# A change to a kernel

A Trainium2 kernel in raw Bass. Each change is traced through the code before it is run; then its result is given, and at the end why.

## The inputs

The reference program's inputs, by name, type and shape:

~~~text
x: float32 [8, 100, 512]
ctx_2048: float32 [8, 361, 512]
mask_BxSxS2_ff0: float32 [8, 100, 361]
L0_xattn_decay: float32 []
L0_xattn_W_in: float32 [512, 512]
L0_xattn_b_in: float32 [512]
L0_xattn_W_out: float32 [512, 512]
L0_xattn_b_out: float32 [512]
L0_xattn_gamma: float32 [512]
L0_xattn_beta: float32 [512]
L0_ffn_w1: float32 [2048, 512]
L0_ffn_w2: float32 [512, 2048]
L0_ffn_gamma: float32 [512]
L1_xattn_wq: float32 [512, 512]
L1_xattn_bq: float32 [512]
L1_xattn_wk: float32 [512, 512]
L1_xattn_bk: float32 [512]
L1_xattn_wv: float32 [512, 512]
L1_xattn_bv: float32 [512]
L1_xattn_wo: float32 [512, 512]
L1_xattn_bo: float32 [512]
L1_ffn_gate_w: float32 [8, 512]
L1_ffn_gate_b: float32 [8]
L1_ffn_bias: float32 [8]
L1_ffn_w1: float32 [8, 352, 512]
L1_ffn_b1: float32 [8, 352]
L1_ffn_w2: float32 [8, 512, 352]
L1_ffn_b2: float32 [8, 512]
~~~

## The kernel

This version passes the check below. Parts that the changes do not touch are left out, as marked.

~~~python
from contextlib import ExitStack
import concourse.bass as bass
from concourse import mybir
ALU = mybir.AluOpType
ACT = mybir.ActivationFunctionType
AX = mybir.AxisListType
F32 = mybir.dt.float32
F32R = mybir.dt.float32r
BF16 = mybir.dt.bfloat16
FP8 = mybir.dt.float8e4
I32 = mybir.dt.int32
B, S, D = 8, 100, 512
T = 361
P = 128
KC = D // P
NT = 3
TC = -(-T // NT)
TP = 364
HEADS, HD = 16, 32
HPC = P // HD
VW = HEADS * HD
FF = 2048
FC = FF // P
NW = 4
WP = D * FF // P // NW
E, EH = 8, 352
EC = P
EHP = 3 * EC
TOPK = 2
NBLK = (B * S * TOPK + E * (P - 1)) // P
ZW = D + E + 8
C_TOK = D + E
LN_EPS, RMS_EPS = 1e-5, 1e-6
MAGIC = 1.5 * 2.0 ** 23
QMAX = 127.0
def block_kernel(nc, x, ctxT, mask, decay, win, b_in, wout, b_out, gamma0, beta0, w1, w2, gammaf,
                 wq, bq, wk, bk, wv, bv, wo, bo, gate_w, gate_b, gate_bias, ew1, eb1, ew2, out):
    with ExitStack() as whole:
        def sb(stack, name, shape, dt=F32):
            return stack.enter_context(nc.sbuf_tensor(name, shape, dt))
        sems = {}
        def sem(name):
            if name not in sems:
                sems[name] = whole.enter_context(nc.semaphore(name))
            return sems[name]
# ... lines 46 to 49 left out
        def after(count):
            return count + 1
        summ_dram = nc.dram_tensor("summary_rows", [B, D], F32, kind="Internal").ap()
        slots_in = nc.dram_tensor("slots_in", [NBLK * P, ZW], F32, kind="Internal").ap()
        sums_out = nc.dram_tensor("sums_out", [B * S + P, D], F32, kind="Internal").ap()
        swo_dram = nc.dram_tensor("wo_scales", [D], F32, kind="Internal").ap()
        CT = sb(whole, "CT", [P, B, KC * TP])
        VS = sb(whole, "VS", [P, B * NT * VW])
        XR = sb(whole, "XR", [P, B, D])
        ident = sb(whole, "ident", [P, P])
        identb = sb(whole, "identb", [P, P], BF16)
        ones = sb(whole, "ones", [P, P])
        before = sb(whole, "before", [P, P])
        zeros = sb(whole, "zeros", [P, ZW // 2])
        cols = sb(whole, "cols", [P, 48])
        ps = whole.enter_context(nc.psum_tensor("ps", [P, 8, 512], F32))
        def vs(b):
            return VS[:, bass.ds(b * (NT * VW), NT * VW)]
        a = ExitStack()
        wkH, wkL = sb(a, "wkH", [P, KC, D], F32R), sb(a, "wkL", [P, KC, D], F32R)
# ... lines 70 to 97 left out
        def stage(i):
            at = 2 * NT * VW + (i % NW) * WP
            return VS[:, at:at + WP]
        bb = ExitStack()
        staging = ExitStack()
        wst = sb(staging, "wst", [P, 2, KC, D])
        wstb = sb(staging, "wstb", [P, 2, KC, D], BF16)
        qn = sb(bb, "qn", [P, 2, KC, S])
        maskS = sb(bb, "maskS", [P, 2, T + 1])
        sN = sb(bb, "sN", [P, HPC, TP])
        pE = sb(bb, "pE", [P, HPC, NT * TC + 1])
        pT = sb(bb, "pT", [P, 2 * KC, NT, S])
        sums, oTs = sb(bb, "sums", [P, 2, HEADS]), sb(bb, "oTs", [P, KC, S])
        nmx = sb(bb, "nmx", [P, HEADS])
        oN = sb(bb, "oN", [P, D])
        oQb = sb(bb, "oQb", [P, D], BF16)
        oQT = sb(bb, "oQT", [P, KC, S], BF16)
        g2 = sb(bb, "g2", [P, D])
        xq2b = sb(bb, "xq2b", [P, D], BF16)
        xq2T = sb(bb, "xq2T", [P, KC, S], BF16)
        xbo = sb(bb, "xbo", [P, D])
        y2 = sb(bb, "y2", [P, D])
        sxB = sb(bb, "sxB", [P, S])
        t1 = sb(bb, "qt", [P, KC, S])
        swqB, bqB = sb(bb, "swqB", [P, KC, S]), sb(bb, "bqB", [P, KC, S])
        bvB, boB, swoB = sb(bb, "bvB", [P, D]), sb(bb, "boB", [P, D]), sb(bb, "swoB", [P, D])
        wqT = sb(bb, "wqT", [P, 2, KC, D], BF16)
        wsm = sb(bb, "wsm", [P, 4, 2, KC])
        bqS = sb(bb, "bqS", [P, KC])
        st6b, mvb = sb(bb, "st6b", [P, 6]), sb(bb, "mvb", [P, 2])
        tb = sb(bb, "tb", [P, 24])
        rinv = sb(bb, "rinv", [P, HEADS])
        bb.close()
        staging.close()
        cc = ExitStack()
        z, zT = sb(cc, "z", [P, B, ZW]), sb(cc, "zT", [P, 2, KC, S])
        st6c, mvc = sb(cc, "st6c", [P, B, 6]), sb(cc, "mvc", [P, B, 2])
        rsc = sb(cc, "rsc", [P, 2, B])
        gwT, gbB = sb(cc, "gwT", [P, KC, E]), sb(cc, "gbB", [P, 2, E])
        sc, sc2, cand = (sb(cc, n_, [P, B, E]) for n_ in ("sc", "sc2", "cand"))
        hot = sb(cc, "hot", [P, 3, B, E])
        best = sb(cc, "best", [P, 2, B])
        first_ = sb(cc, "first", [P, 2, B])
        iot = sb(cc, "iot", [P, B, E])
        gate = sb(cc, "gate", [P, 4, B])
# ... lines 143 to 154 left out
        C_MAGIC, C_NMAGIC, C_HALF, C_DEC, C_K, C_SUM = 0, 1, 2, 3, 4, 5
        C_EXP = 6
        def batches(eng, body):
            body(0, 0, 0, True, False)
            with eng.Fori(0, B // 2 - 1) as it:
                body(it * 2 + 1, 1, it, False, False)
                body(it * 2 + 2, 0, it + 1, False, False)
            body(B - 1, 1, B // 2 - 1, False, True)
        def passes(eng, body):
            with eng.Fori(0, B - 1) as b:
                body(b, False)
            body(B - 1, True)
        def blocks(body):
            for s in range(NBLK + 1):
                body(s, s % 2, s // 2)
        def started(s):
            return s > 0
        def within(s, ahead):
            return s + ahead < NBLK
        def block_expert(engine, s):
            return nc.values_load(blk_x[0:1, bass.ds(s, 1)], engines=[engine], min_val=0, max_val=E - 1,
                                  skip_runtime_bounds_check_because="it is a count held to E - 1 when made")
        def chain(eng, name, per):
            class Chain:
                def turn(self, t):
                    self.base, self.k = t * per, 0
                def __call__(self, ins, by_itself=False):
                    self.k += 1
                    ins.then_inc(sem(name), 1)
                    if by_itself:
                        alone(eng, (name, self.base + self.k))
                    else:
                        eng.wait_ge(sem(name), self.base + self.k)
                def end(self):
                    assert self.k == per, (name, self.k)
            return Chain()
        TURN = 2
        def groups_mixed(groups):
            return groups + 2
        def behind(b, i, first):
            if i >= 0:
                return b, i
            return None if first else (b - 1, i + HEADS)
        def read_by_heads(eng, b):
            for r in range(HPC):
                eng.wait_ge(sem(f"score{r}"), after((b + 1) * KC))
        def alone(eng, *waits):
            for name, v in waits:
                eng.wait_ge(sem(name), v)
            eng.sem_inc(sem("gone_on"), 1)
        block = whole.enter_context(nc.Block())
        @block.sync
        def _(sp):
# ... lines 208 to 230 left out
            for i in range(NBLK // 4):
                sp.dma_start(slots_in[i * 4 * P:(i + 1) * 4 * P].rearrange("(p r) (q c) -> p (r q) c", r=4, q=2),
                             zeros[:].unsqueeze(1).to_broadcast([P, 8, ZW // 2])).then_inc(sem("slots_zero"), 16)
            sp.wait_ge(sem("summ_ready"), 1)
            sp.dma_start(summ_dram, summ).then_inc(sem("scratch_out"), 16)
# ... lines 236 to 252 left out
            def expert_loads(b, j, more):
                if more:
                    sp.wait_ge(sem("mask_used"), b + 1)
                    sp.dma_start(maskS[0:S, j, 0:T], mask[b + 2]).then_inc(sem(f"mask_in{j}"), 16)
                read_by_heads(sp, b)
                sp.dma_start(CT[:, b, 0:KC * EH], ew1[b]).then_inc(sem("experts_in"), 16)
                sp.wait_ge(sem("mixed"), groups_mixed((b + 1) * KC))
                sp.dma_start(vs(b)[0:EC, 0:3 * D], ew2[b]).then_inc(sem("experts_in"), 16)
            with sp.Fori(0, B // 2 - 1) as it:
# ... lines 262 to 272 left out
            def load_block(s):
                sp.dma_start(xin[:, s % 2], slots_in[s * P:(s + 1) * P]).then_inc(sem(f"x_in{s % 2}"), 16)
# ... lines 275 to 284 left out
        def _(g):
            n = [0]
            def step(ins):
                n[0] += 1
                ins.then_inc(sem("pool_setup"), 1)
                g.wait_ge(sem("pool_setup"), n[0])
# ... lines 291 to 300 left out
            def rsqrt(dst, src, tmp, eps, tag, count, width=1):
                g.tensor_scalar(tmp, src, eps, None, ALU.add).then_inc(sem(tag + "_t"), 1)
                g.wait_ge(sem(tag + "_t"), count)
                half = cols[0:S, C_HALF:C_HALF + 1]
                half = half if width == 1 else half.to_broadcast([S, width])
                return g.tensor_tensor(dst, tmp, half, ALU.pow)
            g.wait_ge(sem("mv_all"), B)
            rsqrt(rs0[0:S, :], mv0[0:S, :, 1], rs0[0:S, :], LN_EPS, "rs_all", 1, B).then_inc(sem("rs_all"), 1)
            def norms(b):
# ... lines 310 to 321 left out
                g.tensor_tensor(tk[0:S, 7:8], tk[0:S, 3:4], tk[0:S, 6:7], ALU.mult).then_inc(sem("uscale"), 1)
            def body(b, last):
                alone(g, ("h_round", b + 1), ("t2", after(b * 2)))
                g.tensor_scalar(hq[0:S, FF // 2:], h[0:S, FF // 2:], -MAGIC, 1.0, ALU.add, ALU.mult)\
                 .then_inc(sem("hq1"), 1)
                if not last:
                    norms(b + 1)
            g.wait_ge(sem("vec_in"), 64)
# ... lines 330 to 333 left out
            g.wait_ge(sem("a_done"), 4)
            for i in range(HPC):
                g.memset(pE[0:S, i, T:NT * TC + 1], 0.0).then_inc(sem("pool_setup"), 1)
            def rstd_b(b):
                alone(g, ("mvB", b + 1))
                rsqrt(tb[0:S, 1:2], mvb[0:S, 1:2], tb[0:S, 0:1], LN_EPS, "rsB_t", b + 1).then_inc(sem("rsB"), 1)
            def norm_x(b):
                alone(g, ("rsB", b + 1), ("xq2b", b))
                g.tensor_scalar(g2[0:S], XR[0:S, b, :], mvb[0:S, 0:1], tb[0:S, 1:2], ALU.subtract, ALU.mult)\
                 .then_inc(sem("normed"), 1)
            def scale_q(b, j):
                g.wait_ge(sem("q_taken"), b + 1)
                g.tensor_tensor(t1[:], t1[:], swqB[:], ALU.mult).then_inc(sem("q_scaled"), 1)
                g.wait_ge(sem("q_scaled"), b + 1)
                g.tensor_tensor(qn[:, j], t1[:], bqB[:], ALU.add).then_inc(sem("q_ready"), 1)
            def with_bo(b):
                g.wait_ge(sem("x3"), after(b))
                g.tensor_tensor(xbo[0:S], XR[0:S, b, :], boB[0:S], ALU.add).then_inc(sem("xbo"), 1)
            def add_bv(b):
                g.wait_ge(sem("o_norm"), after(b + 1))
                g.tensor_tensor(oN[0:S], oN[0:S], bvB[0:S], ALU.add).then_inc(sem("o_biased"), 1)
            def x_out(b):
                g.wait_ge(sem("y2"), b + 1)
                g.wait_ge(sem("xbo"), b + 1)
                g.tensor_tensor(XR[0:S, b, :], y2[0:S], xbo[0:S], ALU.add).then_inc(sem("x3"), 1)
            def body(b, j, u, first, last):
                if not last:
                    rstd_b(b + 1)
                    norm_x(b + 1)
                if not first:
                    with_bo(b - 1)
                    add_bv(b - 1)
                if not last:
                    scale_q(b + 1, 1 - j)
                if not first:
                    x_out(b - 1)
            rstd_b(0)
            norm_x(0)
            scale_q(0, 0)
            g.wait_ge(sem("bvo_in"), 48)
            for b in range(B):
                body(b, b % 2, b // 2, b == 0, b == B - 1)
            with_bo(B - 1)
            add_bv(B - 1)
            x_out(B - 1)
            g.wait_ge(sem("x3"), after(B))
            g.tensor_copy(cols[:, 20:21], cols[:, 1:2]).then_inc(sem("b_done"), 1)
            g.wait_ge(sem("b_done"), 4)
            g.iota(iot[:], [[0, B], [1, E]], base=0, channel_multiplier=0, allow_small_or_imprecise_dtypes=True)\
             .then_inc(sem("c_setup"), 1)
            g.iota(blk_no[:], [[1, NBLK], [0, E]], base=0, channel_multiplier=0, allow_small_or_imprecise_dtypes=True)\
             .then_inc(sem("c_setup"), 1)
            for j in range(2):
                g.memset(hs[:, j, EH:EH + 1], 1.0).then_inc(sem("c_setup"), 1)
                g.memset(hs[:, j, EH + 1:EHP], 0.0).then_inc(sem("c_setup"), 1)
            g.iota(z[0:S, :, C_TOK:ZW], [[S, B], [0, ZW - C_TOK]], base=1, channel_multiplier=1,
# ... lines 390 to 410 left out
        def _(act):
            act.wait_ge(sem("biases_in"), 48)
            act.activation(cols[:, C_EXP:C_EXP + 1], cols[:, C_DEC:C_DEC + 1], ACT.Exp, scale=-1.0)\
               .then_inc(sem("decay_exp"), 1)
            act.wait_ge(sem("stage_in0"), 16)
            act.copy(wkH[:].rearrange("p k n -> p (k n)"), stage(0)).then_inc(sem("wkvH"), 1)
            act.wait_ge(sem("stage_in1"), 16)
            act.copy(wvH[:].rearrange("p k n -> p (k n)"), stage(1)).then_inc(sem("wkvH"), 1)
            act.wait_ge(sem("consts"), 1)
            def high_context(b):
                act.copy(cxH[:].rearrange("p k t -> p (k t)"), CT[:, b, :]).then_inc(sem("cxH"), 1)
            for w in range(2):
                for c in range(NW):
                    slot = (2 + c) % NW
                    act.wait_ge(sem(f"stage_in{slot}"), 16 * (w + 1 + (slot < 2)))
                    if w + c:
                        act.wait_ge(sem("abs_sum"), NW * w + c)
                    act.activation(hq[:, 0:WP], stage(slot), ACT.Abs, accum_out=asum[:, w, c:c + 1])\
                       .then_inc(sem("abs_sum"), 1)
                if w == 1:
# ... lines 431 to 434 left out
                for c in range(NW):
                    act.activation(stage(2 + c), stage(2 + c), ACT.Identity, bias=cols[:, C_MAGIC:C_MAGIC + 1],
                                   scale=wsc[:, w, 2:3]).then_inc(sem("w_round"), 1)
            def body(b, last):
                for m in range(KC):
                    if m == KC - 1:
                        act.wait_ge(sem("t1"), after(b + 1))
                        act.copy(xqT[:].rearrange("p k s -> p (k s)"), ps[:, 6, 0:KC * S // 2].bitcast(BF16))\
                           .then_inc(sem("xqT"), 1)
                    alone(act, ("k_mm", b * KC + m + 1))
                    act.activation(CT[:, b, m * TP:(m + 1) * TP], ps[:, m % 2, 0:TP], ACT.Identity,
                                   bias=biases[:, 1, m:m + 1]).then_inc(sem("k_copied"), 1)
                act.wait_ge(sem("dq1"), b + 1)
                act.wait_ge(sem("hq0"), after(b))
                act.wait_ge(sem("hq1"), after(b))
                for m in range(4):
                    act.wait_ge(sem("g1"), after(b * 4 + m + 1))
                    act.activation(h[0:S, m * 512:(m + 1) * 512], ps[0:S, 2 + m, :], ACT.Gelu,
                                   scale=tk[0:S, 12:13]).then_inc(sem("gelu"), 1)
                for half in range(2):
                    act.wait_ge(sem("t2"), after(b * 2 + 1 + half))
                    act.copy(hqT[:, half * 8:half * 8 + 8, :].rearrange("p k s -> p (k s)"),
                             ps[:, 6 + half, 0:4 * S].bitcast(BF16)).then_inc(sem("hqT0"), 1)
                if not last:
                    alone(act, ("v_mm", after((b + 1) * NT)))
                    high_context(b + 1)
            passes(act, body)
            act.wait_ge(sem("hqT0"), after(2 * B))
            act.copy(cols[:, 21:22], cols[:, 0:1]).then_inc(sem("a_done"), 1)
            act.wait_ge(sem("a_done"), 4)
            act.wait_ge(sem("wscale"), 2)
            for w in range(2):
                for j in range(KC):
                    act.activation(wst[:, w, j, :], wst[:, w, j, :], ACT.Identity, bias=cols[:, C_MAGIC:C_MAGIC + 1],
                                   scale=wsm[:, 2, w, j:j + 1]).then_inc(sem("wq_round"), 1)
            for i in range(0, 8, 2):
                act.wait_ge(sem("wq_t"), i + 1)
                act.copy(wqT[:, i // KC, i % KC, :], ps[:, i, 0:D // 2].bitcast(BF16)).then_inc(sem("wqT_act"), 1)
            def turned_x(b):
                act.wait_ge(sem("xq2_t"), b + 1)
                act.copy(xq2T[:].rearrange("p k s -> p (k s)"), ps[:, 7, 0:KC * S // 2].bitcast(BF16))\
                   .then_inc(sem("xq2T"), 1)
            def turned_o(b):
                act.wait_ge(sem("oq_t"), b + 1)
                act.copy(oQT[:].rearrange("p k s -> p (k s)"), ps[:, 7, 0:KC * S // 2].bitcast(BF16))\
                   .then_inc(sem("oQT"), 1)
            def copy_turned(bt, ht):
                r, n = ht % 2, bt * 8 + ht // 2
                act.wait_ge(sem(f"p_turned{r}"), after(n + 1))
                act.wait_ge(sem("mixed"), groups_mixed(bt * KC + ht // HPC - 1))
                act.copy(pT[0:TC, ht % (2 * HPC)].rearrange("p c s -> p (c s)"), ps[0:TC, 4 + r, 0:NT * S])\
                   .then_inc(sem(f"p_copied{r}"), 1)
            def body(b, j, u, first, last):
                for h_ in range(HEADS):
                    g, q = h_ // HPC, h_ % HPC
                    act.wait_ge(sem(f"masked{q}"), after(b * KC + g + 1))
                    if not (first and g == 0):
                        act.wait_ge(sem(f"p_turned{h_ % 2}"), after(b * 8 + h_ // 2 - 1))
                    act.activation(pE[0:S, q, 0:T], sN[0:S, q, 0:T], ACT.Exp, scale=-1.0, bias=nmx[0:S, h_:h_ + 1],
                                   accum_out=sums[0:S, j, h_:h_ + 1]).then_inc(sem(f"exp{q}"), 1)
                    at_turn = behind(b, h_ - TURN, first)
                    if at_turn:
                        copy_turned(*at_turn)
                    if h_ == 6 and not last:
                        turned_x(b + 1)
                    if h_ == 2 and not first:
                        rows_out(b - 1)
                    if h_ == 11 and not first:
                        turned_o(b - 1)
            def rows_out(b):
                act.wait_ge(sem("mixed"), groups_mixed((b + 1) * KC))
                act.wait_ge(sem("o_back"), after(b))
                act.copy(oTs[:].rearrange("p k s -> p (k s)"), ps[:, 6, 0:KC * S]).then_inc(sem("oT_out"), 1)
            act.wait_ge(sem("wq_t"), 8)
            turned_x(0)
            batches(act, body)
            for ht in range(HEADS - TURN, HEADS):
                copy_turned(B - 1, ht)
            rows_out(B - 1)
            turned_o(B - 1)
            act.wait_ge(sem("oQT"), after(B))
            act.copy(cols[:, 21:22], cols[:, 1:2]).then_inc(sem("b_done"), 1)
            act.wait_ge(sem("b_done"), 4)
            for b in range(B):
                act.wait_ge(sem("z_t"), b + 1)
                act.copy(zT[:, b % 2].rearrange("p k s -> p (k s)"), ps[:, b % 2, 0:KC * S]).then_inc(sem("zT"), 1)
            act.wait_ge(sem("gap"), 1)
            act.activation(gate[0:S, 1], gate[0:S, 0], ACT.Exp).then_inc(sem("gap_exp"), 1)
            def step(s, j, u):
                if started(s):
                    act.wait_ge(sem("h_turned"), s)
                    act.copy(hTe[0:EC, 1 - j].rearrange("p c s -> p (c s)"), ps[0:EC, 5 - j, 0:3 * P])\
                       .then_inc(sem("hT"), 1)
                if within(s, 0):
                    act.wait_ge(sem("h_biased"), s + 1)
                    act.activation(hs[:, j, 0:EH], hb[:, j], ACT.Silu).then_inc(sem("h_act"), 1)
                if started(s):
                    act.wait_ge(sem("y_mm"), s)
                    if s > 2:
                        act.wait_ge(sem(f"y_out{1 - j}"), 16 * ((s - 1) // 2))
                    act.wait_ge(sem("x_taken"), s)
                    act.activation(yb[:, 1 - j], ps[:, 7 - j, :], ACT.Copy, scale=share[:, s - 1:s])\
                       .then_inc(sem("y_copied"), 1)
            act.wait_ge(sem("c_setup"), 8)
            blocks(step)
        @block.tensor
        def _(pe):
            for name in credited:
                pe.sem_inc(sem(name), 1)
            pe.sem_inc(sem("mixed"), 2)
            pe.wait_ge(sem("consts"), 1)
            def weight_total(w):
                pe.wait_ge(sem("abs_sum"), NW * (w + 1))
                pe.matmul(ps[:, 5, w * NW:(w + 1) * NW], ones[:, :], asum[:, w, :], start=True, stop=True)\
                  .then_inc(sem("pe_once"), 1)
            pe.wait_ge(sem("kvw"), KC * B)
# ... lines 551 to 564 left out
            def keys(b, m):
                if m < 2:
                    pe.wait_ge(sem("v_copied"), after(b * NT))
                else:
                    pe.wait_ge(sem("k_copied"), after(b * KC + m - 1))
# ... lines 570 to 576 left out
            def values(b, c):
                if c < 2:
                    pe.wait_ge(sem("k_copied"), after(b * KC + c + 3))
                else:
                    pe.wait_ge(sem("v_copied"), after(b * NT + 1))
                n = 0
                for cx, wt in ((cxH, wvH), (cxH, wvL), (cxL, wvH)):
                    for k in range(KC):
                        mm = pe.matmul(ps[0:TC, c % 2, :], cx[:, k, c * TC:(c + 1) * TC], wt[:, k, :],
                                       start=(n == 0), stop=(n == 3 * KC - 1))
                        n += 1
                mm.then_inc(sem("v_mm"), 1)
            def body(b, last):
                pe.wait_ge(sem("cxL"), b + 1)
                for m in range(KC - 1):
                    keys(b, m)
                pe.wait_ge(sem("xqb"), b + 1)
                pe.wait_ge(sem("hqT0"), after(b * 2))
                for k in range(KC):
                    mm = pe.transpose(ps[:, 6, k * S // 2:(k + 1) * S // 2].bitcast(BF16), xqb[0:S, k * P:(k + 1) * P],
                                      identb[0:S, 0:S])
                mm.then_inc(sem("t1"), 1)
                keys(b, KC - 1)
                alone(pe, ("xqT", b + 1), ("ternary", NW), ("gelu", after(b * 4)))
                for m in range(4):
                    for k in range(KC):
                        mm = pe.matmul(ps[0:S, 2 + m, :], xqT[:, k, :], w1q[:, k * FF + m * 512:k * FF + (m + 1) * 512],
                                       start=(k == 0), stop=(k == KC - 1))
                    mm.then_inc(sem("g1"), 1)
                values(b, 0)
                values(b, 1)
                pe.wait_ge(sem("hq0"), after(b + 1))
                pe.wait_ge(sem("hq1"), after(b + 1))
                pe.wait_ge(sem("x2"), after(b))
                for half in range(2):
                    for k in range(8):
                        mm = pe.transpose(ps[:, 6 + half, k * S // 2:(k + 1) * S // 2].bitcast(BF16),
                                          hq[0:S, (half * 8 + k) * P:(half * 8 + k + 1) * P], identb[0:S, 0:S])
                    mm.then_inc(sem("t2"), 1)
                values(b, 2)
                alone(pe, ("hqT0", after(b * 2 + 2)), ("ternary", 2 * NW))
                for k in range(FC):
                    mm = pe.matmul(ps[0:S, 7, :], hqT[:, k, :], w2q[:, k * D:(k + 1) * D],
                                   start=(k == 0), stop=(k == FC - 1))
                mm.then_inc(sem("g2"), 1)
            passes(pe, body)
            pe.wait_ge(sem("x2"), after(B))
            pe.matmul(ps[:, 0, 0:1], ones[:, :], ones[:, 0:1], start=True, stop=True).then_inc(sem("a_done"), 1)
            pe.wait_ge(sem("a_done"), 4)
            for i in range(8):
# ... lines 627 to 634 left out
            def turn_rows(src, name, b):
                for k in range(KC):
                    mm = pe.transpose(ps[:, 7, k * S // 2:(k + 1) * S // 2].bitcast(BF16), src[0:S, k * P:(k + 1) * P],
                                      identb[0:S, 0:S])
                mm.then_inc(sem(name), 1)
            def queries(b):
                pe.wait_ge(sem("xq2T"), b + 1)
                pe.transpose(ps[:, 7, KC * S:(KC + 1) * S], tb[0:S, 4:5].to_broadcast([S, P]), ident[0:S, 0:S])
                for m in range(KC):
                    for k in range(KC):
                        mm = pe.matmul(ps[:, 7, m * S:(m + 1) * S], wqT[:, 0, k, m * P:(m + 1) * P], xq2T[:, k, :],
                                       start=(k == 0), stop=(k == KC - 1))
                mm.then_inc(sem("q_mm"), 1)
            def out_rows(b):
                pe.wait_ge(sem("oQT"), after(b + 1))
                for k in range(KC):
                    mm = pe.matmul(ps[0:S, 7, :], oQT[:, k, :], wqT[:, 1, k, :], start=(k == 0), stop=(k == KC - 1))
                mm.then_inc(sem("wo_mm"), 1)
            def scores(b, g):
                if g == 0:
                    pe.wait_ge(sem("q_ready"), b + 1)
                for r in range(HPC):
                    pe.wait_ge(sem(f"masked{r}"), after(b * KC + g))
                for r in range(HPC):
                    at = slice(r * HD, (r + 1) * HD)
                    pe.matmul(ps[0:S, r, 0:T], qn[at, b % 2, g, :], CT[at, b, g * TP:g * TP + T], start=True, stop=True)\
                      .then_inc(sem(f"score{r}"), 1)
            def turn_head(b, h_):
                r, n = h_ % 2, b * 8 + h_ // 2
                pe.wait_ge(sem(f"exp{h_ % HPC}"), after(b * KC + h_ // HPC + 1))
                pe.wait_ge(sem(f"p_copied{r}"), after(n))
                for c in range(NT):
                    mm = pe.transpose(ps[0:TC, 4 + r, c * S:(c + 1) * S], pE[0:S, h_ % HPC, c * TC:(c + 1) * TC],
                                      ident[0:S, 0:S])
                mm.then_inc(sem(f"p_turned{r}"), 1)
            def mix_group(b, g):
                for r in range(2):
                    pe.wait_ge(sem(f"p_copied{r}"), after(b * 8 + 2 * g + 2))
                if g == 0:
                    pe.wait_ge(sem("oT_out"), after(b))
                for c in range(NT):
                    for r in range(HPC):
                        at = c * VW + (g * HPC + r) * HD
                        mm = pe.matmul(ps[r * HD:(r + 1) * HD, 6, g * S:(g + 1) * S], vs(b)[0:TC, at:at + HD],
                                       pT[0:TC, (g * HPC + r) % (2 * HPC), c, :], start=(c == 0), stop=(c == NT - 1))
                mm.then_inc(sem("mixed"), 1)
            def rows_back(b):
                pe.wait_ge(sem("oT_out"), after(b + 1))
                pe.wait_ge(sem("x3"), after(b))
                for k in range(KC):
                    mm = pe.transpose(ps[0:S, 7, k * P:(k + 1) * P], oTs[:, k, :], ident[:, :])
                mm.then_inc(sem("o_back"), 1)
            def body(b):
                for h_ in range(HEADS):
                    g = h_ // HPC
                    if h_ % HPC == 0:
                        if g < KC - 1:
                            scores(b, g + 1)
                        elif b < B - 1:
                            scores(b + 1, 0)
                    turn_head(b, h_)
                    if h_ % HPC == 1 and b * KC + g:
                        mix_group(*divmod(b * KC + g - 1, KC))
                    if h_ == 2 and b:
                        rows_back(b - 1)
                    if h_ == 5 and b < B - 1:
                        pe.wait_ge(sem("xq2b"), b + 2)
                        pe.wait_ge(sem("o_norm"), after(b))
                        turn_rows(xq2b, "xq2_t", b + 1)
                    if h_ == 7 and b < B - 1:
                        queries(b + 1)
                    if h_ == 10 and b:
                        pe.wait_ge(sem("oQb"), after(b))
                        if b < B - 1:
                            pe.wait_ge(sem("q_taken"), b + 2)
                        turn_rows(oQb, "oq_t", b - 1)
                    if h_ == 11 and b:
                        out_rows(b - 1)
            pe.wait_ge(sem("xq2b"), 1)
# ... lines 714 to 723 left out
            pe.wait_ge(sem("x3"), after(B))
            pe.matmul(ps[:, 0, 0:1], ones[:, :], ones[:, 0:1], start=True, stop=True).then_inc(sem("b_done"), 1)
            pe.wait_ge(sem("b_done"), 4)
            pe.wait_ge(sem("experts_in"), 32 * E)
            pe.wait_ge(sem("c_in"), 64)
            for b in range(B + 1):
                if b < B:
                    pe.wait_ge(sem("z"), b + 1)
                    for k in range(KC):
                        mm = pe.transpose(ps[:, b % 2, k * S:(k + 1) * S], z[0:S, b, k * P:(k + 1) * P],
                                          ident[0:S, 0:S])
                    mm.then_inc(sem("z_t"), 1)
                if b:
# ... lines 737 to 744 left out
            for d in range(1, B):
                pe.matmul(ps[0:S, 3, d * E:B * E], ones[0:S, 0:S], both[:, 0:(B - d) * E],
                          start=False, stop=(d == B - 1))
            for b in range(B):
                mm = pe.matmul(ps[:, 4, 0:E], ones[0:S, :], both[:, b * E:(b + 1) * E], start=(b == 0), stop=(b == B - 1))
            mm.then_inc(sem("counts"), 1)
            def turn_x(s, j, u):
                pe.wait_ge(sem(f"x_in{j}"), u * 16 + 16)
                for k in range(KC):
                    mm = pe.transpose(ps[:, j, k * P:(k + 1) * P], xin[:, j, k * P:(k + 1) * P], ident[:, :])
                mm.then_inc(sem("x_turned"), 1)
            def step(s, j, u):
                if within(s, 0):
                    e = block_expert(mybir.EngineType.PE, s)
                    pe.wait_ge(sem("xT"), s + 1)
                    for k in range(KC):
                        mm = pe.matmul(ps[:, 2 + j, 0:EH], xT[:, j, k, :], CT[:, e, k * EH:(k + 1) * EH],
                                       start=(k == 0), stop=(k == KC - 1))
                    mm.then_inc(sem("h_mm"), 1)
                if started(s):
                    pe.wait_ge(sem("h_act"), s)
                    for c in range(3):
                        mm = pe.transpose(ps[0:EC, 5 - j, c * P:(c + 1) * P], hs[:, 1 - j, c * EC:(c + 1) * EC], ident[:, :])
                    mm.then_inc(sem("h_turned"), 1)
                if within(s, 1):
                    turn_x(s + 1, 1 - j, u + j)
                if started(s):
                    e = block_expert(mybir.EngineType.PE, s - 1)
                    pe.wait_ge(sem("hT"), s)
                    for c in range(3):
                        mm = pe.matmul(ps[:, 7 - j, :], hTe[0:EC, 1 - j, c, :], vs(e)[0:EC, c * D:(c + 1) * D],
                                       start=(c == 0), stop=(c == 2))
                    mm.then_inc(sem("y_mm"), 1)
# ... lines 778 to 781 left out
        def _(dve):
# ... lines 783 to 800 left out
            for b in range(B):
                dve.wait_ge(sem(f"ctx_in{b}"), 16)
                for k in range(KC):
# ... lines 804 to 806 left out
                    dve.tensor_tensor_reduce(out=junk[i % 3], in0=CT[:, b, k * TP:k * TP + T], in1=cw[:, 0:T],
                                             scale=1.0, scalar=0.0, op0=ALU.mult, op1=ALU.add,
                                             accum_out=kvw[:, k, b:b + 1]).then_inc(sem("kvw"), 1)
            def w_scale(w):
                dve.wait_ge(sem("pe_once"), 2 * w + 2)
                ch(dve.tensor_reduce(wsc[:, w, 0:1], ps[:, 5, w * NW:(w + 1) * NW], AX.X, ALU.add))
                ch(dve.tensor_scalar(wsc[:, w, 1:2], wsc[:, w, 0:1], 1.0 / (D * FF), 1e-5, ALU.mult, ALU.max))
                dve.reciprocal(wsc[:, w, 2:3], wsc[:, w, 1:2]).then_inc(sem("w_scale"), 1)
            def ternary(w):
                dst = (w1q, w2q)[w]
                for c in range(NW):
                    dve.wait_ge(sem("w_round"), NW * w + c + 1)
                    ch(dve.tensor_scalar(stage(2 + c), stage(2 + c), MAGIC - 1.0, MAGIC + 1.0, ALU.max, ALU.min))
                    dve.tensor_scalar(dst[:, c * WP:(c + 1) * WP], stage(2 + c), MAGIC, None, ALU.subtract,
                                      saturate=False).then_inc(sem("ternary"), 1)
            dve.wait_ge(sem("pe_once"), 1)
            dve.tensor_tensor(xm[:], ps[:, 7, 0:KC * B].rearrange("p (k b) -> p k b", k=KC),
                              biases[:, 2, :].unsqueeze(2).to_broadcast([P, KC, B]), ALU.add).then_inc(sem("xm"), 1)
            w_scale(0)
            ternary(0)
# ... lines 827 to 833 left out
            def low_context(b):
                dve.wait_ge(sem("cxH"), b + 1)
                dve.tensor_tensor(cxL[:].rearrange("p k t -> p (k t)"), CT[:, b, :],
                                  cxH[:].rearrange("p k t -> p (k t)").bitcast(F32), ALU.subtract)\
                   .then_inc(sem("cxL"), 1)
# ... lines 839 to 860 left out
            def ffn_rows(b):
# ... lines 862 to 878 left out
                chr_.end()
            def body(b, last):
                ch.turn(b)
                xr = XR[0:S, b, :]
                dve.wait_ge(sem("gelu"), after(b * 4))
                dve.tensor_scalar(tk[0:S, 12:13], tk[0:S, 9:10], wsc[0:S, 0, 1:2], 1.0 / QMAX, ALU.mult, ALU.mult)\
                   .then_inc(sem("dq1"), 1)
                for m in range(4):
                    dve.wait_ge(sem("gelu"), after(b * 4 + m + 1))
                    ins = dve.tensor_reduce(tk[0:S, 14 + m:15 + m], h[0:S, m * 512:(m + 1) * 512], AX.X, ALU.max,
                                            apply_absolute_value=True)
                ch(ins)
                ch(dve.tensor_reduce(tk[0:S, 18:19], tk[0:S, 14:18], AX.X, ALU.max))
                ch(dve.tensor_scalar(tk[0:S, 19:20], tk[0:S, 18:19], 1e-5, None, ALU.max))
                ch(dve.reciprocal(tk[0:S, 20:21], tk[0:S, 19:20]))
                ch(dve.tensor_scalar(tk[0:S, 21:22], tk[0:S, 20:21], QMAX, None, ALU.mult))
                dve.tensor_scalar(h[0:S, FF // 2:], h[0:S, FF // 2:], tk[0:S, 21:22], MAGIC, ALU.mult, ALU.add)\
                   .then_inc(sem("h_round"), 1)
                ch(dve.tensor_scalar(h[0:S, 0:FF // 2], h[0:S, 0:FF // 2], tk[0:S, 21:22], MAGIC, ALU.mult, ALU.add))
                dve.wait_ge(sem("t2"), after(b * 2))
                dve.tensor_scalar(hq[0:S, 0:FF // 2], h[0:S, 0:FF // 2], MAGIC, None, ALU.subtract)\
                   .then_inc(sem("hq0"), 1)
                for c in range(NT):
                    if c == NT - 1 and not last:
                        rows(b + 1)
                    dve.wait_ge(sem("v_mm"), after(b * NT + c + 1))
                    dve.tensor_copy(vs(b)[0:TC, c * VW:(c + 1) * VW], ps[0:TC, c % 2, :]).then_inc(sem("v_copied"), 1)
                if not last:
                    low_context(b + 1)
                ch(dve.tensor_scalar(tk[0:S, 22:23], tk[0:S, 19:20], wsc[0:S, 1, 1:2], 1.0 / QMAX, ALU.mult, ALU.mult))
                if not last:
                    ffn_rows(b + 1)
                dve.wait_ge(sem("g2"), after(b + 1))
                dve.scalar_tensor_tensor(out=xr, in0=ps[0:S, 7, :], scalar=tk[0:S, 22:23], in1=xr,
                                         op0=ALU.mult, op1=ALU.add).then_inc(sem("x2"), 1)
                ch.end()
            rows(0)
            ffn_rows(0)
# ... lines 917 to 928 left out
            dve.wait_ge(sem("wscale"), 1)
            dve.reciprocal(wsm[:, 2], wsm[:, 1]).then_inc(sem("wscale"), 1)
            dve.wait_ge(sem("wqo_in"), 48)
            inv = float(HD) ** -0.5
            for m in range(KC):
                dve.tensor_scalar(swqB[:, m, :], ones[:, 0:S], wsm[:, 1, 0, m:m + 1], inv, ALU.mult, ALU.mult)
                ch(dve.tensor_scalar(bqB[:, m, :], ones[:, 0:S], bqS[:, m:m + 1], inv, ALU.mult, ALU.mult))
            for i in range(8):
                dve.wait_ge(sem("wq_round"), i + 1)
                dve.tensor_scalar(wstb[:, i // KC, i % KC, :], wst[:, i // KC, i % KC, :], MAGIC, None, ALU.subtract)\
                   .then_inc(sem("wq_b"), 1)
            for i in range(1, 8, 2):
                dve.wait_ge(sem("wq_t"), i + 1)
                dve.tensor_copy(wqT[:, i // KC, i % KC, :], ps[:, i, 0:D // 2].bitcast(BF16)).then_inc(sem("wqT_dve"), 1)
            dve.wait_ge(sem("bvo_in"), 48)
            chp, chf = chain(dve, "dve_prep", 6), chain(dve, "dve_finish", 5)
            def row_scale(ch, rows, am, scale, inv_):
                ch(dve.tensor_reduce(am, rows, AX.X, ALU.max, apply_absolute_value=True))
                ch(dve.tensor_scalar(scale, am, 1.0 / QMAX, 1e-8, ALU.mult, ALU.max))
                ch(dve.reciprocal(inv_, scale))
            def prep_stats(b, j):
                chp.turn(b)
                chp(dve.bn_stats(st6b[0:S], XR[0:S, b, :]), True)
                dve.bn_aggr(mvb[0:S], st6b[0:S]).then_inc(sem("mvB"), 1)
            def prep_scale(b, j):
                dve.wait_ge(sem("normed"), b + 1)
                row_scale(chp, g2[0:S], tb[0:S, 3:4], tb[0:S, 4:5], tb[0:S, 5:6])
            def prep_round(b, j):
                chp(dve.tensor_scalar(g2[0:S], g2[0:S], tb[0:S, 5:6], MAGIC, ALU.mult, ALU.add))
                dve.tensor_scalar(xq2b[0:S], g2[0:S], MAGIC, None, ALU.subtract).then_inc(sem("xq2b"), 1)
            def prep_rescale(b, j):
                dve.wait_ge(sem("q_mm"), b + 1)
                chp(dve.tensor_copy(sxB[:], ps[:, 7, KC * S:(KC + 1) * S]))
                dve.tensor_tensor(t1[:], ps[:, 7, 0:KC * S].rearrange("p (k s) -> p k s", k=KC),
                                  sxB[:].unsqueeze(1).to_broadcast([P, KC, S]), ALU.mult).then_inc(sem("q_taken"), 1)
            def finish1(b, j):
                chf.turn(b)
                dve.wait_ge(sem("o_back"), after(b + 1))
                chf(dve.reciprocal(rinv[0:S], sums[0:S, j]))
                dve.tensor_tensor(oN[0:S].rearrange("p (h w) -> p h w", h=HEADS),
                                  ps[0:S, 7, :].rearrange("p (h w) -> p h w", h=HEADS),
                                  rinv[0:S].unsqueeze(2).to_broadcast([S, HEADS, HD]), ALU.mult).then_inc(sem("o_norm"), 1)
            def finish3(b, j):
                dve.wait_ge(sem("o_biased"), b + 1)
                row_scale(chf, oN[0:S], tb[0:S, 6:7], tb[0:S, 7:8], tb[0:S, 8:9])
            def finish4(b, j):
                chf(dve.tensor_scalar(oN[0:S], oN[0:S], tb[0:S, 8:9], MAGIC, ALU.mult, ALU.add))
                dve.tensor_scalar(oQb[0:S], oN[0:S], MAGIC, None, ALU.subtract).then_inc(sem("oQb"), 1)
            def finish5(b, j):
                dve.wait_ge(sem("wo_mm"), b + 1)
                dve.wait_ge(sem("x3"), after(b))
                (dve.scalar_tensor_tensor(out=y2[0:S], in0=ps[0:S, 7, :], scalar=tb[0:S, 7:8], in1=swoB[0:S],
                                          op0=ALU.mult, op1=ALU.mult).then_inc(sem("y2"), 1))
                chf.end()
            def body(b, j, u, first, last):
                dve.wait_ge(sem(f"mask_in{j}"), 16 * u + 16)
                for h_ in range(HEADS):
                    q, n = h_ % HPC, b * KC + h_ // HPC
                    alone(dve, (f"score{q}", after(n + 1)), (f"exp{q}", after(n)))
                    dve.tensor_tensor_reduce(out=sN[0:S, q, 0:T], in0=ps[0:S, q, 0:T], in1=maskS[0:S, j, 0:T],
                                             scale=-1.0, scalar=3.4e38, op0=ALU.add, op1=ALU.min,
                                             accum_out=nmx[0:S, h_:h_ + 1]).then_inc(sem(f"masked{q}"), 1)
                    if not first and h_ in finish_at:
                        finish_at[h_](b - 1, 1 - j)
                    if not last and h_ in prep_at:
                        prep_at[h_](b + 1, 1 - j)
                dve.tensor_copy(cols[:, 24:25], cols[:, 0:1]).then_inc(sem("mask_used"), 1)
            finish_at = {7: finish1, 9: finish3, 10: finish4, 15: finish5}
            prep_at = {0: prep_stats, 4: prep_scale, 5: prep_round, 12: prep_rescale}
            for step in prep_at.values():
                step(0, 0)
            batches(dve, body)
            for step in finish_at.values():
                step(B - 1, (B - 1) % 2)
            dve.wait_ge(sem("x3"), after(B))
            dve.tensor_copy(cols[:, 22:23], cols[:, 1:2]).then_inc(sem("b_done"), 1)
            dve.wait_ge(sem("b_done"), 4)
            dve.wait_ge(sem("c_in"), 64)
            dve.wait_ge(sem("c_setup"), 8)
            ch = once
            for b in range(B):
                ch(dve.bn_stats(st6c[0:S, b, :], XR[0:S, b, :]))
                dve.bn_aggr(mvc[0:S, b, :], st6c[0:S, b, :]).then_inc(sem("mv_all"), 1)
            dve.wait_ge(sem("rs_all"), 2)
            for b in range(B):
# ... lines 1014 to 1016 left out
            def over_b(v):
                return v.unsqueeze(1).to_broadcast([S, B, E])
            def over_e(v):
                return v.unsqueeze(2).to_broadcast([S, B, E])
            ch(dve.tensor_tensor(sc2[0:S], ps[0:S, 2, 0:B * E].rearrange("p (b e) -> p b e", b=B),
                                 over_b(gbB[0:S, 0]), ALU.add))
# ... lines 1023 to 1037 left out
            ch(dve.tensor_scalar(gate[0:S, 0], gate[0:S, 1], 1.0, None, ALU.add))
            ch(dve.reciprocal(gate[0:S, 2], gate[0:S, 0]))
            ch(dve.tensor_tensor(gate[0:S, 3], gate[0:S, 1], gate[0:S, 2], ALU.mult))
            ch(dve.tensor_tensor(cand[0:S], hot[0:S, 0], over_e(gate[0:S, 2]), ALU.mult))
# ... lines 1042 to 1047 left out
            ch(dve.tensor_scalar(need[:, 2], need[:, 1], MAGIC, None, ALU.subtract))
            ch(dve.tensor_tensor_scan(out=need[:, 3], data0=ones[:, 0:E], data1=need[:, 2], initial=0.0,
                                      op0=ALU.mult, op1=ALU.add))
            ch(dve.tensor_tensor(need[:, 4], need[:, 3], need[:, 2], ALU.subtract))
# ... lines 1052 to 1063 left out
            def copy_x(s, j):
                dve.wait_ge(sem("x_turned"), s + 1)
                dve.tensor_copy(xT[:, j].rearrange("p k s -> p (k s)"), ps[:, j, :]).then_inc(sem("xT"), 1)
            def take_x(s, j, e):
                dve.tensor_copy(share[:, s:s + 1], xin[:, j, bass.ds(D + e, 1)])
                ch(dve.tensor_scalar(vacant[:, s:s + 1], xin[:, j, C_TOK:C_TOK + 1], 0.0, part[:], ALU.is_equal, ALU.mult))
                dve.tensor_scalar(backI[:, s:s + 1], xin[:, j, C_TOK:C_TOK + 1], vacant[:, s:s + 1], -1.0, ALU.add, ALU.add)\
                   .then_inc(sem("x_taken"), 1)
            def step(s, j, u):
                if within(s, 0):
                    e = block_expert(mybir.EngineType.DVE, s)
                    take_x(s, j, e)
                    alone(dve, ("h_mm", s + 1))
                    dve.tensor_tensor(hb[:, j], ps[:, 2 + j, 0:EH], b1B[:, e, :], ALU.add).then_inc(sem("h_biased"), 1)
                if within(s, 1):
                    copy_x(s + 1, 1 - j)
            copy_x(0, 0)
            blocks(step)
def kernel(**inputs):
# ... lines 1083 to 1086 left out
    def chunked(w):
        return w.reshape(-1, P, w.shape[-1]).transpose(1, 0, 2)
    def column(v):
        return v.reshape(-1, P).T
    def pieces(w):
        return w.reshape(P, NW, -1).transpose(1, 0, 2)
# ... lines 1093 to 1126 left out
    for name, v in laid:
        arrays[f"in_{name}"] = np.ascontiguousarray(v)
        args.append(nc.dram_tensor(f"in_{name}", v.shape, F32, kind="ExternalInput").ap())
    args.append(nc.dram_tensor("out_0", (B, S, D), F32, kind="ExternalOutput").ap())
# ... lines 1131 to 1134 left out
~~~

## The check

Each version is built for the chip and then run in the instruction-level simulator with its race detector on. The run must end, and the outputs must be finite and agree with the reference within bounds. A version can fail by a data race, a semaphore race, a deadlock, NaN or inf, wrong values, a read of memory that it has not written, or a refusal by the build. The simulator fills memory that was never written with NaN and refuses most reads of bytes that still belong to an earlier tile.

## Change 1, to the kernel above

~~~diff
--- before.py
+++ after.py
@@ -107,7 +107,7 @@
         sN = sb(bb, "sN", [P, HPC, TP])
         pE = sb(bb, "pE", [P, HPC, NT * TC + 1])
         pT = sb(bb, "pT", [P, 2 * KC, NT, S])
-        sums, oTs = sb(bb, "sums", [P, 2, HEADS]), sb(bb, "oTs", [P, KC, S])
+        rinvT, oTs = sb(bb, "rinvT", [P, S]), sb(bb, "oTs", [P, 2, KC, S])
         nmx = sb(bb, "nmx", [P, HEADS])
         oN = sb(bb, "oN", [P, D])
         oQb = sb(bb, "oQb", [P, D], BF16)
@@ -126,7 +126,6 @@
         bqS = sb(bb, "bqS", [P, KC])
         st6b, mvb = sb(bb, "st6b", [P, 6]), sb(bb, "mvb", [P, 2])
         tb = sb(bb, "tb", [P, 24])
-        rinv = sb(bb, "rinv", [P, HEADS])
         bb.close()
         staging.close()
         cc = ExitStack()
@@ -349,9 +348,6 @@
             def with_bo(b):
                 g.wait_ge(sem("x3"), after(b))
                 g.tensor_tensor(xbo[0:S], XR[0:S, b, :], boB[0:S], ALU.add).then_inc(sem("xbo"), 1)
-            def add_bv(b):
-                g.wait_ge(sem("o_norm"), after(b + 1))
-                g.tensor_tensor(oN[0:S], oN[0:S], bvB[0:S], ALU.add).then_inc(sem("o_biased"), 1)
             def x_out(b):
                 g.wait_ge(sem("y2"), b + 1)
                 g.wait_ge(sem("xbo"), b + 1)
@@ -362,7 +358,6 @@
                     norm_x(b + 1)
                 if not first:
                     with_bo(b - 1)
-                    add_bv(b - 1)
                 if not last:
                     scale_q(b + 1, 1 - j)
                 if not first:
@@ -374,7 +369,6 @@
             for b in range(B):
                 body(b, b % 2, b // 2, b == 0, b == B - 1)
             with_bo(B - 1)
-            add_bv(B - 1)
             x_out(B - 1)
             g.wait_ge(sem("x3"), after(B))
             g.tensor_copy(cols[:, 20:21], cols[:, 1:2]).then_inc(sem("b_done"), 1)
@@ -490,27 +484,19 @@
                     act.wait_ge(sem(f"masked{q}"), after(b * KC + g + 1))
                     if not (first and g == 0):
                         act.wait_ge(sem(f"p_turned{h_ % 2}"), after(b * 8 + h_ // 2 - 1))
-                    act.activation(pE[0:S, q, 0:T], sN[0:S, q, 0:T], ACT.Exp, scale=-1.0, bias=nmx[0:S, h_:h_ + 1],
-                                   accum_out=sums[0:S, j, h_:h_ + 1]).then_inc(sem(f"exp{q}"), 1)
+                    act.activation(pE[0:S, q, 0:T], sN[0:S, q, 0:T], ACT.Exp, scale=-1.0, bias=nmx[0:S, h_:h_ + 1]).then_inc(sem(f"exp{q}"), 1)
                     at_turn = behind(b, h_ - TURN, first)
                     if at_turn:
                         copy_turned(*at_turn)
-                    if h_ == 6 and not last:
+                    if h_ == 7 and not last:
                         turned_x(b + 1)
-                    if h_ == 2 and not first:
-                        rows_out(b - 1)
                     if h_ == 11 and not first:
                         turned_o(b - 1)
-            def rows_out(b):
-                act.wait_ge(sem("mixed"), groups_mixed((b + 1) * KC))
-                act.wait_ge(sem("o_back"), after(b))
-                act.copy(oTs[:].rearrange("p k s -> p (k s)"), ps[:, 6, 0:KC * S]).then_inc(sem("oT_out"), 1)
             act.wait_ge(sem("wq_t"), 8)
             turned_x(0)
             batches(act, body)
             for ht in range(HEADS - TURN, HEADS):
                 copy_turned(B - 1, ht)
-            rows_out(B - 1)
             turned_o(B - 1)
             act.wait_ge(sem("oQT"), after(B))
             act.copy(cols[:, 21:22], cols[:, 1:2]).then_inc(sem("b_done"), 1)
@@ -670,8 +656,11 @@
             def mix_group(b, g):
                 for r in range(2):
                     pe.wait_ge(sem(f"p_copied{r}"), after(b * 8 + 2 * g + 2))
-                if g == 0:
-                    pe.wait_ge(sem("oT_out"), after(b))
+                pe.wait_ge(sem("oT_out"), after(b * KC + g))
+                for c in range(NT):
+                    for r in range(HPC):
+                        pe.matmul(ps[r * HD:(r + 1) * HD, 6, KC * S:(KC + 1) * S], ones[0:TC, 0:HD],
+                                  pT[0:TC, (g * HPC + r) % (2 * HPC), c, :], start=(c == 0), stop=(c == NT - 1))
                 for c in range(NT):
                     for r in range(HPC):
                         at = c * VW + (g * HPC + r) * HD
@@ -679,10 +668,10 @@
                                        pT[0:TC, (g * HPC + r) % (2 * HPC), c, :], start=(c == 0), stop=(c == NT - 1))
                 mm.then_inc(sem("mixed"), 1)
             def rows_back(b):
-                pe.wait_ge(sem("oT_out"), after(b + 1))
+                pe.wait_ge(sem("oT_out"), after((b + 1) * KC))
                 pe.wait_ge(sem("x3"), after(b))
                 for k in range(KC):
-                    mm = pe.transpose(ps[0:S, 7, k * P:(k + 1) * P], oTs[:, k, :], ident[:, :])
+                    mm = pe.transpose(ps[0:S, 7, k * P:(k + 1) * P], oTs[:, b % 2, k, :], ident[:, :])
                 mm.then_inc(sem("o_back"), 1)
             def body(b):
                 for h_ in range(HEADS):
@@ -695,9 +684,9 @@
                     turn_head(b, h_)
                     if h_ % HPC == 1 and b * KC + g:
                         mix_group(*divmod(b * KC + g - 1, KC))
-                    if h_ == 2 and b:
+                    if h_ == 3 and b:
                         rows_back(b - 1)
-                    if h_ == 5 and b < B - 1:
+                    if h_ == 6 and b < B - 1:
                         pe.wait_ge(sem("xq2b"), b + 2)
                         pe.wait_ge(sem("o_norm"), after(b))
                         turn_rows(xq2b, "xq2_t", b + 1)
@@ -941,7 +930,8 @@
                 dve.wait_ge(sem("wq_t"), i + 1)
                 dve.tensor_copy(wqT[:, i // KC, i % KC, :], ps[:, i, 0:D // 2].bitcast(BF16)).then_inc(sem("wqT_dve"), 1)
             dve.wait_ge(sem("bvo_in"), 48)
-            chp, chf = chain(dve, "dve_prep", 6), chain(dve, "dve_finish", 5)
+            chd = chain(dve, "dve_divide", KC)
+            chp, chf = chain(dve, "dve_prep", 6), chain(dve, "dve_finish", 4)
             def row_scale(ch, rows, am, scale, inv_):
                 ch(dve.tensor_reduce(am, rows, AX.X, ALU.max, apply_absolute_value=True))
                 ch(dve.tensor_scalar(scale, am, 1.0 / QMAX, 1e-8, ALU.mult, ALU.max))
@@ -961,15 +951,20 @@
                 chp(dve.tensor_copy(sxB[:], ps[:, 7, KC * S:(KC + 1) * S]))
                 dve.tensor_tensor(t1[:], ps[:, 7, 0:KC * S].rearrange("p (k s) -> p k s", k=KC),
                                   sxB[:].unsqueeze(1).to_broadcast([P, KC, S]), ALU.mult).then_inc(sem("q_taken"), 1)
+            def divide(b, j, g):
+                dve.wait_ge(sem("mixed"), groups_mixed(b * KC + g + 1))
+                if g == 0:
+                    chd.turn(b)
+                chd(dve.reciprocal(rinvT[:], ps[:, 6, KC * S:(KC + 1) * S]))
+                dve.tensor_tensor(oTs[:, j, g, :], ps[:, 6, g * S:(g + 1) * S], rinvT[:], ALU.mult).then_inc(sem("oT_out"), 1)
+                if g == KC - 1:
+                    chd.end()
             def finish1(b, j):
                 chf.turn(b)
                 dve.wait_ge(sem("o_back"), after(b + 1))
-                chf(dve.reciprocal(rinv[0:S], sums[0:S, j]))
-                dve.tensor_tensor(oN[0:S].rearrange("p (h w) -> p h w", h=HEADS),
-                                  ps[0:S, 7, :].rearrange("p (h w) -> p h w", h=HEADS),
-                                  rinv[0:S].unsqueeze(2).to_broadcast([S, HEADS, HD]), ALU.mult).then_inc(sem("o_norm"), 1)
+                dve.tensor_tensor(oN[0:S], ps[0:S, 7, :], bvB[0:S], ALU.add).then_inc(sem("o_norm"), 1)
             def finish3(b, j):
-                dve.wait_ge(sem("o_biased"), b + 1)
+                dve.wait_ge(sem("o_norm"), after(b + 1))
                 row_scale(chf, oN[0:S], tb[0:S, 6:7], tb[0:S, 7:8], tb[0:S, 8:9])
             def finish4(b, j):
                 chf(dve.tensor_scalar(oN[0:S], oN[0:S], tb[0:S, 8:9], MAGIC, ALU.mult, ALU.add))
@@ -988,16 +983,21 @@
                     dve.tensor_tensor_reduce(out=sN[0:S, q, 0:T], in0=ps[0:S, q, 0:T], in1=maskS[0:S, j, 0:T],
                                              scale=-1.0, scalar=3.4e38, op0=ALU.add, op1=ALU.min,
                                              accum_out=nmx[0:S, h_:h_ + 1]).then_inc(sem(f"masked{q}"), 1)
+                    at_divide = behind(b, h_ // HPC * HPC - 2 * HPC, first)
+                    if at_divide and h_ % HPC == 2:
+                        divide(at_divide[0], j if h_ >= 2 * HPC else 1 - j, at_divide[1] // HPC)
                     if not first and h_ in finish_at:
                         finish_at[h_](b - 1, 1 - j)
                     if not last and h_ in prep_at:
                         prep_at[h_](b + 1, 1 - j)
                 dve.tensor_copy(cols[:, 24:25], cols[:, 0:1]).then_inc(sem("mask_used"), 1)
-            finish_at = {7: finish1, 9: finish3, 10: finish4, 15: finish5}
+            finish_at = {8: finish1, 9: finish3, 10: finish4, 15: finish5}
             prep_at = {0: prep_stats, 4: prep_scale, 5: prep_round, 12: prep_rescale}
             for step in prep_at.values():
                 step(0, 0)
             batches(dve, body)
+            for g in range(KC - 2, KC):
+                divide(B - 1, (B - 1) % 2, g)
             for step in finish_at.values():
                 step(B - 1, (B - 1) % 2)
             dve.wait_ge(sem("x3"), after(B))
~~~

### Trace

1. The hunks in order.
- Buffers: `sums` and `rinv` go. `rinvT` [P, S] comes, and `oTs` becomes [P, 2, KC, S].
- Pool: `add_bv` and its calls go, with the wait on `o_norm` and the increment of `o_biased`.
- Scalar: Exp loses `accum_out`; `rows_out` goes with its waits on `mixed` and `o_back`; `turned_x` moves from head 6 to 7.
- PE: `mix_group` gains a ones matmul into bank 6, columns 400:500, and waits on `oT_out` for every group. `rows_back` reads `oTs[:, b % 2]` and moves to head 3; `turn_rows` for xq2b moves to head 6.
- Vector: a new chain `chd`, semaphore "dve_divide", four per turn; `chf` falls from 5 to 4; new `divide`; new `finish1`; `finish3` waits on `o_norm`; `divide` is called at heads 2, 6, 10 and 14, and twice in the tail; `finish1` moves to head 8.

2. Space. `oTs` grows by 1600 bytes per partition, `rinvT` adds 400, and `sums` and `rinv` give back 128 + 64. Net growth is 1808 bytes. Some allocations are in lines left out, so the total cannot be formed.

3. Bank 6. The columns reach (KC + 1) * S = 500 of 512, so they stay in one bank. Does the second accumulation group harm the first? The ones matmuls of all three c finish before the value matmul with `start=(c == 0)`. That start clears the written bits of each 32-partition quadrant, while the Trainium skill states that the data stays. The four r are four quadrants. Nothing accumulates into 400:500 afterwards in that group, so the sums survive.

4. Values. `ones[0:TC, 0:HD]` is [121, 32] and the moving operand is [121, 100], giving [32, 100] at partition r*32. Columns 361:364 of `pE` are zeroed by `g.memset(pE[0:S, i, T:NT * TC + 1], 0.0)`, so the 363 summed entries give the softmax denominator, repeated over the head's 32 partitions. Dividing before the transpose is the same algebra, and `finish1` then adds `bvB`, whose load DVE has awaited by `bvo_in`.

5. Bank 6 between PE and Vector. `divide(b, g)` waits `groups_mixed(b * KC + g + 1)`, and `mix_group(b, g)` waits `oT_out` at `after(b * KC + g)`. For b = 1, g = 2: PE needs 6 divides plus the credit, and Vector needs 7 groups plus 2. The two alternate strictly. The list `credited` is in lines left out; `oT_out` was already waited through `after`.

6. `divide` placement. `behind(b, h_ // HPC * HPC - 2 * HPC, first)` at h_ = 2 gives i = -8, so (b-1, 8), group 2. At h_ = 6 it gives (b-1, 12), group 3. At 10 and 14 it gives (b, 0) and (b, 4), groups 0 and 1. In body(0) the first two are None. The parity argument is 1 - j for batch b-1 and j for b, which matches `oTs[:, b % 2]`.

7. Progress. `rows_back(b-1)` at PE head 3 needs divide(b-1, 3) at Vector head 6. That needs the scores of group 1, issued at PE head 0, and `mix_group(b-1, 3)` at PE head 1. `turn_rows` at PE head 6 needs `finish1` at Vector head 8, whose scores of group 2 are issued at PE head 4. Scalar head 7 then takes `turned_x`. No cycle shows here. The reuse of `oTs` half j two batches later follows `finish1`'s wait on `o_back`.

8. The chain `chd`. `turn(t)` sets `self.base, self.k = t * per, 0` in Python while the code is being traced, and `__call__` emits `eng.wait_ge(sem(name), self.base + self.k)`. `chd.turn(b)` runs only at g == 0, which is head 10 of body b, yet groups 2 and 3 of that batch are traced in the next body. Does `base` stay right across `batches`?
- body(0): turn(0), base 0; groups 0 and 1 wait for 1 and 2.
- The Fori body is traced once, with `it` a run-time value. Its first half is b = it*2 + 1. At heads 2 and 6 `chd` still holds base 0, a Python number, so the emitted waits are the constants 3 and 4. `end()` sees k = 4 and is content.
- Head 10 then sets base (it*2+1)*4, which head 14 uses too. The second half, b = it*2 + 2, uses that base for groups 2 and 3, and then sets (it*2+2)*4.

9. Run it. Trip it = 0: the batch is 0 and waits 3 and 4 are right. Trip it = 1: the batch is 2. Before its group 2 the count is 2*4 + 2 = 10; the reciprocal will make it 11, but the emitted wait asks only for 3. It passes at once. The following lines are
`chd(dve.reciprocal(rinvT[:], ps[:, 6, KC * S:(KC + 1) * S]))` and
`dve.tensor_tensor(oTs[:, j, g, :], ps[:, 6, g * S:(g + 1) * S], rinvT[:], ALU.mult)`.
Nothing else sits between them. The multiply reads all of `rinvT` while the reciprocal that writes it has no awaited completion. The Trainium skill says that the Vector engine's drain does not make a same-engine read after write safe without a semaphore. Group 3 of batch 2 repeats it with 4 against 12, and trip it = 2 does so for batch 4.

10. Could another wait order the pair? `mixed` is awaited before the reciprocal, not after it. `oT_out` is raised by the multiply itself. None does.

11. The same state after the loop: body(B - 1) traces groups 2 and 3 of batch 6 with base (it*2+2)*4, where `it` is the ended loop's variable. If it still holds 2, the wait is 27 and right; if it was advanced to 3, the wait is 35, which the count of 27 cannot reach. A builder could also refuse the dead register. The lines do not settle which. In the tail, `chd` has base 28 from turn(7), so 31 and 32 are right.

12. Other chains. `chp` turns at head 0 and ends by head 12; `chf` turns at head 8 and ends at head 15, with one call fewer: three in `row_scale` and one in `finish4` make 4. Both stay inside one body. Only `chd` crosses.

13. Weighing. The certain fault is the stale constant wait in the second trip of the loop, leaving `rinvT` written and read unordered. The leftover loop variable after the loop is met later in the run, though a refusal at build would come earlier. The forecast is a data race on `rinvT`, with a hang or refusal from the dead loop variable as the alternative.

Verdict before the run: it fails with a data race (chance of passing: 4 in 100).

### Result

The version failed with a data race.

~~~text
RaceCondition: Single-core race (core 0)
READ(rinvT) without proper synchronization with prior op WRITE(rinvT) which is DVE instruction #579, but this READ is only synchronized with DVE instructions through #573.
Prior Instruction I-6220 : DVE Reciprocal wait:S[mixed]>=R[DVE_tmp_6217] out=[dt.float32@rinvT_set:[[100, 128], [1, 100]]] in=[dt.float32@ps_set+3472:[[4096, 128], [1, 100]]]  update:S[dve_divide]++1
Current Instruction I-6222 : DVE TensorTensor wait:S[dve_divide]>=3 out=[dt.float32@oTs_set+200:[[800, 128], [1, 100]]] in=[dt.float32@ps_set+3272:[[4096, 128], [1, 100]], dt.float32@rinvT_set:[[100, 128], [1, 100]]] op=AluOpType.mult  update:S[oT_out]++1
~~~

## Trying a fix

Steps 8 and 9 found this fault: the READ of `rinvT` in I-6222 carries their constant `S[dve_divide]>=3` for group 2, which on the second trip cannot await I-6220's Reciprocal. The base must come from each group's own number; that also mends group 3 and step 11.

~~~diff
--- before.py
+++ after.py
@@ -931,5 +931,5 @@
                 dve.tensor_copy(wqT[:, i // KC, i % KC, :], ps[:, i, 0:D // 2].bitcast(BF16)).then_inc(sem("wqT_dve"), 1)
             dve.wait_ge(sem("bvo_in"), 48)
-            chd = chain(dve, "dve_divide", KC)
+            chd = chain(dve, "dve_divide", 1)
             chp, chf = chain(dve, "dve_prep", 6), chain(dve, "dve_finish", 4)
             def row_scale(ch, rows, am, scale, inv_):
@@ -954,10 +954,8 @@
             def divide(b, j, g):
                 dve.wait_ge(sem("mixed"), groups_mixed(b * KC + g + 1))
-                if g == 0:
-                    chd.turn(b)
+                chd.turn(b * KC + g)
                 chd(dve.reciprocal(rinvT[:], ps[:, 6, KC * S:(KC + 1) * S]))
                 dve.tensor_tensor(oTs[:, j, g, :], ps[:, 6, g * S:(g + 1) * S], rinvT[:], ALU.mult).then_inc(sem("oT_out"), 1)
-                if g == KC - 1:
-                    chd.end()
+                chd.end()
             def finish1(b, j):
                 chf.turn(b)
~~~

Each divide now waits for `b * KC + g + 1`, exactly the count its reciprocal reaches, with `b` taken from the body that emits it. No base crosses a body, so the tail after the loop uses plain numbers. Rewriting `rinvT` is ordered through `oT_out`, PE and `mixed`. The totals stay 32 increments and no buffer changes. The remaining risk is a fault later in the run that the race hid, most likely around the left-out PE tail. Chance of passing: 87 in 100.

The patched version passed the check.

The run confirms the whole patch: the race on `rinvT` is gone and nothing in the left-out PE tail failed, where the forecast had guessed at a risk. Its two hunks were not tested singly, and the patched version was not run on a chip. It cures the fault with one wait per divide, as before, and keeps every part of the change. It gives up one tracing check: `end()` no longer counts four divides per batch. No other printed chain crosses a body.

## Why change 1 failed

The deciding rule comes from the code: `chain.turn` stores its base in Python while the code is traced, so in a run-time loop such a wait is right on every trip only if its base is set ahead of it in the same traced loop body, from that trip's loop variable. Before the change, `finish1` called `chf.turn(b)` itself, just ahead of the reciprocal of `rinv`, and that protected the pair.

On a chip (not run) this is harm: the Trainium skill's Vector page says the drain does not make a same-engine read after write safe, and measured stale reads between adjacent instructions. Stale `rinvT` gives wrong quotients.

The trace in hindsight. Steps 8 and 9 decided it, and they hold. With the patched version's formula the counts come to 11 and 12 for groups 2 and 3 of batch 2, 27 and 28 for batch 6, and 31 and 32 in the tail, all right.

Steps 2 and 5 leaned on left-out lines. Step 11 named a second fault and left it open: after the loop, base `(it*2+2)*4` in `body(B - 1)`. The failing version was built and reached the simulator, so the build did not refuse it; whether that wait would be 27 or 35 no run shows. The patched version has no such base there, since each wait takes its batch and group from the arguments of `divide`.

To carry over. When a helper holds a wait count set at tracing time, check that each use inside a run-time loop comes after its reset within the traced loop body. Here the body held resets too, but only after the two stale uses; across the back edge the count goes stale.
